# A change to a kernel

A Trainium2 kernel in Tile for eight cores. Each change is traced through the code before it is run; then its result is given, and at the end why.

## The inputs

From the reference program:

~~~python
kernel_name = 'mk_cond_seq_d1_seqx_r2_a3c5b6'
~~~

The reference program's inputs, by name, type and shape, before any split over the cores:

~~~text
x: bfloat16 [2, 2048, 576]
cond_1152: bfloat16 [2, 576]
L0_cond_w_mod: bfloat16 [576, 3456]
L0_cond_b_mod: bfloat16 [3456]
L0_cond_w_qkv: bfloat16 [576, 1728]
L0_cond_b_qkv: bfloat16 [1728]
L0_cond_g_q: bfloat16 [36]
L0_cond_g_k: bfloat16 [36]
L0_cond_w_proj: bfloat16 [576, 576]
L0_cond_b_proj: bfloat16 [576]
L0_cond_w1: bfloat16 [576, 2304]
L0_cond_b1: bfloat16 [2304]
L0_cond_w2: bfloat16 [2304, 576]
L0_cond_b2: bfloat16 [576]
~~~

## The kernel

This version passes the check below. Parts that the changes do not touch are left out, as marked.

~~~python
import concourse.bass as bass
import concourse.tile as tile
from concourse import mybir
from concourse.kernels.custom_comms import mesh
from concourse.masks import make_identity
BF = mybir.dt.bfloat16
F32 = mybir.dt.float32
AF = mybir.ActivationFunctionType
ALU = mybir.AluOpType
AX = mybir.AxisListType
GROUP = [list(range(8))]
EPS = 1e-6
H = 576
NT = 16
NS = 9
LIMIT = 70.0
def input_shard_spec():
    return {}
def kernel(tc, ins, outs):
    nc = tc.nc
    x = ins["x"]
    cond = ins["cond_1152"]
# ... lines 23 to 26 left out
    w1, b1 = ins["L0_cond_w1"], ins["L0_cond_b1"]
# ... lines 28 to 35 left out
    cst = es.enter_context(tc.sbuf_pool(name="cst", bufs=1))
    wk = es.enter_context(tc.sbuf_pool(name="wk", bufs=2))
    pp1 = es.enter_context(tc.sbuf_pool(name="pp1", bufs=1))
    ov = es.enter_context(tc.sbuf_pool(name="ov", bufs=1))
    dr = es.enter_context(tc.tile_pool(name="dr", bufs=2, space=bass.MemoryType.DRAM))
    epool = es.enter_context(tc.sbuf_pool(name="ep", bufs=19))
    ps_s = es.enter_context(tc.psum_pool(name="ps_s", bufs=2))
    ps_av = es.enter_context(tc.psum_pool(name="ps_av", bufs=1))
    ps_bg = es.enter_context(tc.psum_pool(name="ps_bg", bufs=1))
    es.enter_context(tc.manual_schedule(engines={mybir.EngineType.PE, mybir.EngineType.Activation, mybir.EngineType.DVE, mybir.EngineType.Pool}))
    turn = [0]
    def bg_name(nm):
        if nm is None:
            turn[0] ^= 1
            nm = "bgA" if turn[0] else "bgB"
        return nm
    def bg_f32(nm=None):
        return ps_bg.tile([128, 512], F32, name=bg_name(nm))
    def bg_bf(nm=None):
        return ps_bg.tile([128, 1024], BF, name=bg_name(nm))
    nc.scalar.preload_act_table_set("natural_log_exp_and_others")
    c3 = cst.tile([3, H], BF, name="c3")
    nc.sync.dma_start(out=c3[0:2, :], in_=cond[:, :])
    nc.sync.dma_start(out=c3[2:3, :], in_=cond[bass.ds(bq, 1), :])
    wma = ov.tile([128, 5, 2 * H], BF, name="wma", offset=0)
    bmrow = cst.tile([1, 6 * H], BF, name="bmrow")
    nc.gpsimd.dma_start(out=bmrow[:, :], in_=b_mod[:].unsqueeze(0))
    def load_wma(eng, v):
        vs = slice(v * H, v * H + H)
        eng.dma_start(out=wma[:, 0:4, vs], in_=w_mod[0:512, vs].rearrange("(k p) c -> p k c", p=128))
        eng.dma_start(out=wma[0:64, 4, vs], in_=w_mod[512:576, vs])
    load_wma(nc.scalar, 1)
    xt = ov.tile([128, NT, H], BF, name="xt", offset=20736)
    xT = ov.tile([128, 5, 2048], BF, name="xT", offset=43776)
    def load_x(t0, t1):
        nc.sync.dma_start(
            out=xt[:, t0:t1, :],
            in_=x[bass.ds(bq, 1), t0 * 128 : t1 * 128, :].rearrange("o (t p) f -> p (o t) f", p=128),
        )
    def load_xT(a, b):
        for k in range(5):
            f0 = k * 128 if k < 4 else H - 128
            nc.sync.dma_start_transpose(
                out=xT[:, k, a:b], in_=x[bass.ds(bq, 1), a:b, f0 : f0 + 128].rearrange("o t f -> (o t) f")
            )
    wraw = ov.tile([128, 5, 432], BF, name="wraw", offset=11520)
    brow = cst.tile([1, 432], BF, name="brow")
    for part in range(3):
        cs = slice(part * 144, part * 144 + 144)
# ... lines 85 to 97 left out
    gg = cst.tile([128, 2], BF, name="gg")
    nc.gpsimd.memset(gg[:], 1.0)
    ident = cst.tile([128, 128], BF, name="ident")
    make_identity(nc, ident[:])
    ones = cst.tile([128, 128], BF, name="ones")
    nc.gpsimd.memset(ones[:], 1.0)
    mhalf = cst.tile([128, 16], F32, name="mhalf")
    nc.gpsimd.memset(mhalf[:], -0.5)
    vaug = cst.tile([128, NT, 4, 48], BF, name="vaug")
    nc.gpsimd.memset(vaug[:, :, :, 36:48], 1.0)
    qns = []
    for half in range(2):
        nc.gpsimd.dma_start(out=gg[half * 64 : half * 64 + 36, 0:1], in_=g_q[:].unsqueeze(1))
        nc.gpsimd.dma_start(out=gg[half * 64 : half * 64 + 36, 1:2], in_=g_k[:].unsqueeze(1))
    epsv = cst.tile([128, 1], F32, name="epsv")
    nc.gpsimd.memset(epsv[:], EPS)
    eps36 = cst.tile([128, 1], F32, name="eps36")
    nc.gpsimd.memset(eps36[:], 36.0 * EPS)
    grow = cst.tile([1, 2, 36], BF, name="grow")
    nc.gpsimd.dma_start(out=grow[:, 0, :], in_=g_q[:].unsqueeze(0))
    nc.gpsimd.dma_start(out=grow[:, 1, :], in_=g_k[:].unsqueeze(0))
    negm = cst.tile([128, NT, 4], BF, name="negm")
    nc.gpsimd.memset(negm[:], 0.0)
    gvec = cst.tile([128, 1], F32, name="gvec")
    nc.gpsimd.memset(gvec[:], 1.0)
    for i in range(4):
        q = cst.tile([128, 2, 8, 64], BF, name=f"qn{i}")
# ... lines 125 to 127 left out
    def rsqrt(t, src, eps):
        nc.scalar.activation(t, src, AF.Ln, bias=eps[:])
        nc.scalar.activation(t, t, AF.Exp, scale=-0.5)
    KP = [128, 128, 128, 128, 64]
# ... lines 132 to 134 left out
    cT = cst.tile([128, 5, 4], F32, name="cT")
    eT = cst.tile([128, 5, 4], F32, name="eT")
    siluT = cst.tile([128, 5, 4], BF, name="siluT")
    siluM = cst.tile([128, 5, 128], BF, name="siluM")
# ... lines 139 to 143 left out
    nc.vector.reciprocal(out=eT[:], in_=eT[:])
    nc.vector.tensor_tensor(out=siluT[:], in0=cT[:], in1=eT[:], op=ALU.mult)
    gsq = cst.tile([1, 36], F32, name="gsq")
    gmax = cst.tile([1, 1], F32, name="gmax")
    flag = cst.tile([1, 1], mybir.dt.int32, name="flag")
# ... lines 149 to 152 left out
    wc = ov.tile([128, 5, 432], BF, name="wc", offset=15840)
    wmean = cst.tile([128, 5, 8], F32, name="wmean")
# ... lines 155 to 166 left out
    for half in range(2):
        sl = slice(half * 64, half * 64 + 36)
        nc.gpsimd.tensor_tensor(out=gvec[sl], in0=gg[sl, 0:1], in1=gg[sl, 1:2], op=ALU.mult)
        nc.gpsimd.tensor_scalar(out=gvec[sl], in0=gvec[sl], scalar1=6.0, scalar2=None, op0=ALU.mult)
    rst = cst.tile([128, NT], F32, name="rst")
    smv = cst.tile([128, NT, 2], F32, name="smv")
    def stats(t0, t1):
        for t in range(t0, t1):
            st = wk.tile([128, 2, 6], F32, name="st")
            for hf in range(2):
                nc.vector.bn_stats(out=st[:, hf, :], in_=xt[:, t, hf * 288 : hf * 288 + 288])
            nc.vector.bn_aggr(out=smv[:, t, :], in_=st[:, :, :])
    def stats_r(t0, t1):
        rsqrt(rst[:, t0:t1], smv[:, t0:t1, 1], epsv)
    sjunk = cst.tile([128, H], BF, name="sjunk")
    sacc = cst.tile([128, 2, 2], F32, name="sacc")
    def stats_act(t0):
        for i in range(2):
            nc.scalar.activation(sjunk[:], xt[:, t0 + i, :], AF.Copy, accum_out=sacc[:, 0, i : i + 1])
        nc.scalar.activation(sacc[:, 0, :], sacc[:, 0, :], AF.Copy, scale=-1.0 / H)
        for i in range(2):
            nc.scalar.activation(
                sjunk[:], xt[:, t0 + i, :], AF.Square, bias=sacc[:, 0, i : i + 1], accum_out=sacc[:, 1, i : i + 1]
            )
        r = rst[:, t0 : t0 + 2]
        nc.scalar.activation(r, sacc[:, 1, :], AF.Ln, bias=epsv[:], scale=1.0 / H)
        nc.scalar.activation(r, r, AF.Exp, scale=-0.5)
# ... lines 194 to 209 left out
    sc1 = cst.tile([128, 5], F32, name="sc1")
    shb = cst.tile([128, 5], F32, name="shb")
    ssM = cst.tile([128, 2, 5, 128], BF, name="ssM")
# ... lines 213 to 219 left out
    ncs = cst.tile([128, 432], F32, name="ncs")
    nc.vector.tensor_scalar(out=ncs[:], in0=pcs[:, 0:432], scalar1=-1.0 / H, scalar2=None, op0=ALU.mult)
    wq = cst.tile([128, 5, 432], BF, name="wq")
    nc.gpsimd.memset(wq[0:64, 4, :], 0.0)
    wsc = cst.tile([128, 432], F32, name="wsc")
    nc.gpsimd.tensor_scalar(out=wsc[:], in0=wc[:, 3, :], scalar1=sc1[:, 3:4], scalar2=None, op0=ALU.mult)
    nc.gpsimd.tensor_tensor(out=wq[:, 3, :], in0=wsc[:], in1=ncs[:], op=ALU.add)
    def scale_w(s):
        sl = slice(0, 128) if s < 4 else slice(64, 128)
        nc.vector.scalar_tensor_tensor(
            out=wq[sl, s, :], in0=wc[sl, s, :], scalar=sc1[sl, s : s + 1], in1=ncs[sl], op0=ALU.mult, op1=ALU.add
        )
# ... lines 232 to 243 left out
    bias = cst.tile([128, 432], F32, name="bias")
    bmean = cst.tile([128, 8], F32, name="bmean")
    nc.vector.tensor_copy(bias[:], pb[:, 0:432])
    nc.vector.tensor_reduce(
        out=bmean[:], in_=bias[:, 0:288].rearrange("p (h d) -> p h d", d=36), axis=AX.X, op=ALU.add
    )
    nc.vector.tensor_scalar(out=bmean[:], in0=bmean[:], scalar1=-1.0 / 36.0, scalar2=None, op0=ALU.mult)
    nc.vector.tensor_tensor(
        out=bias[:, 0:288].rearrange("p (h d) -> p h d", d=36),
        in0=bias[:, 0:288].rearrange("p (h d) -> p h d", d=36),
        in1=bmean[:].unsqueeze(2).to_broadcast([128, 8, 36]),
        op=ALU.add,
    )
    for b in range(2):
        nc.gpsimd.tensor_copy(
            siluM[:, :, b * 64 : b * 64 + 64], siluT[:, :, b : b + 1].to_broadcast([128, 5, 64])
        )
    qT = cst.tile([128, 2, 2048], BF, name="qT")
    kT = cst.tile([128, 2, 2048], BF, name="kT")
    qks, sss = {}, {}
    def qkv_a(m, us=(0, 1)):
        if m not in qks:
            qks[m] = [wk.tile([128, 2, 288], BF, name="qk", bufs=4), None]
        qk = qks[m][0]
        for u in us:
            t = 2 * m + u
            if m == 0:
                pq = ps_av.tile([128, 512], F32, name="accB" if u else "accA")
            else:
                pq = bg_f32()
            for i, s in enumerate((0, 1, 2, 4, 3)):
                nc.tensor.matmul(
                    pq[:, 0:432],
                    lhsT=xT[:, s, t * 128 : t * 128 + 128],
# ... lines 278 to 281 left out
            nc.vector.scalar_tensor_tensor(
# ... lines 283 to 285 left out
                in1=bias[:, 0:288],
                op0=ALU.mult,
                op1=ALU.add,
            )
            nc.scalar.activation(
                vaug[:, t, :, 0:36],
                pq[:, 288:432].rearrange("p (h d) -> p h d", d=36),
                AF.Copy,
                scale=rst[:, t : t + 1],
            )
        if 1 not in us:
            return
        sq = wk.tile([128, 2, 288], BF, name="sq")
        nc.vector.tensor_tensor(out=sq[:], in0=qk[:], in1=qk[:], op=ALU.mult)
        qks[m][1] = sq
    def qkv_b(m):
        qk, sq = qks[m]
        ss = wk.tile([128, 16], F32, name="ss")
        nc.vector.tensor_reduce(
            out=ss[:], in_=sq[:].rearrange("p u (h d) -> p (u h) d", d=36), axis=AX.X, op=ALU.add
        )
        rsqrt(ss[:], ss[:], eps36)
        sss[m] = ss
    def qkv_c(m):
        qk, sq = qks[m]
        nc.gpsimd.tensor_copy(qns[m % 4][:, :, 0:4, 36], negm[:, 2 * m : 2 * m + 2, :])
        (nc.vector if m < 2 else nc.gpsimd).tensor_tensor(
            out=qns[m % 4][:].rearrange("p u h e -> p (u h) e")[:, :, 0:36],
            in0=qk[:].rearrange("p u (h d) -> p (u h) d", d=36),
            in1=sss[m][:].unsqueeze(2).to_broadcast([128, 16, 36]),
            op=ALU.mult,
        )
    def qkt(m, strided=True):
        qn = qns[m % 4]
        pt = bg_bf()
        for u in range(2):
            for g in range(4):
                nc.tensor.transpose(
                    pt[:, (g * 2 + u) * 128 : (g * 2 + u) * 128 + 128],
                    qn[:, u, 2 * g : 2 * g + 2, :].rearrange("p h e -> p (h e)"),
                    ident[:],
                )
        tok = slice(m * 256, m * 256 + 256)
        nc.vector.tensor_scalar(
            out=qT[:, :, tok]
            if not strided
            else qT[:, :, (m // 2) * 512 : (m // 2) * 512 + 512].rearrange("p g (j i) -> p g j i", j=4)[
                :, :, :, (m % 2) * 64 : (m % 2) * 64 + 64
# ... lines 334 to 338 left out
            scalar2=None,
            op0=ALU.mult,
        )
        nc.scalar.activation(kT[:, :, tok], pt[:, 512:1024].rearrange("p (g t) -> p g t", g=2), AF.Copy)
    w1s = ov.tile([128, 5, 18 * 128], BF, name="w1s", offset=20736)
    w2s = ov.tile([128, 18, H], BF, name="w2s", offset=0)
    wps = cst.tile([72, 8, H], BF, name="wps")
    gm = {}
    def late_loads():
        nc.sync.dma_start(out=wps[:], in_=w_proj[:, :].rearrange("(k p) c -> p k c", p=72))
        nc.sync.dma_start(out=w1s[:, 0:4, :], in_=w1[0:512, :].rearrange("(k p) c -> p k c", p=128))
        nc.sync.dma_start(out=w1s[0:64, 4, :], in_=w1[512:576, :])
        nc.sync.dma_start(out=w1s[64:65, 4, :], in_=b1[:].unsqueeze(0))
    def late_loads2():
        nc.sync.dma_start(out=w2s[:], in_=w2[:, :].rearrange("(k p) c -> p k c", p=128))
    wmb = {}
    def load_mod(v):
        wmb[v] = ov.tile([128, 5, H], BF, name=f"wmb{v}", offset=(0, 5760, 0, 11520)[v - 2])
        nc.sync.dma_start(
            out=wmb[v][:, 0:4, :], in_=w_mod[0:512, v * H : v * H + H].rearrange("(k p) c -> p k c", p=128)
        )
        nc.sync.dma_start(out=wmb[v][0:64, 4, :], in_=w_mod[512:576, v * H : v * H + H])
    def mod_units(v, nm=None):
        gm[v] = cst.tile([128, H], F32, name=f"gm{v}")
        t = gm[v]
        for n in range(2):
            p = bg_f32(nm)
            ns = slice(n * 288, n * 288 + 288)
            for k in range(6):
                nc.tensor.matmul(
                    p[:, 0:288],
                    lhsT=siluM[0 : KP[k], k, :] if k < 5 else ones[0:1, :],
                    rhs=wmb[v][0 : KP[k], k, ns] if k < 5 else bmrow[0:1, v * H + n * 288 : v * H + n * 288 + 288],
                    start=(k == 0),
                    stop=(k == 5),
                )
                if k == 2:
                    yield
            nc.vector.tensor_scalar(
                out=t[:, ns], in0=p[:, 0:288], scalar1=1.0 if v == 4 else 0.0, scalar2=None, op0=ALU.add
            )
            yield
    gbp = cst.tile([128, H], F32, name="gbp")
    gb2 = cst.tile([128, H], F32, name="gb2")
# ... lines 383 to 385 left out
    def load_bias(v, bvec):
        bbs[v] = pp1.tile([128, H], BF, name=f"bb{v}")
        nc.sync.dma_start(out=bbs[v][:], in_=bvec[:].unsqueeze(0).to_broadcast([128, H]))
    def bias_vec(v, dst):
        nc.vector.tensor_tensor(out=dst[:], in0=bbs[v][:], in1=gm[v][:], op=ALU.mult)
    def emit_s(c, pair, kt):
        S = ps_s.tile([128, 2, 512], F32, name="S")
        for h in range(2):
            sl = slice(h * 64, h * 64 + 64)
            nc.tensor.matmul(
                S[:, h, :],
                lhsT=kT[sl, pair, kt * 128 : kt * 128 + 128],
                rhs=qT[sl, pair, c * 512 : c * 512 + 512],
                start=True,
                stop=True,
            )
        E = epool.tile([128, 2, 512], BF, name="E")
        nc.scalar.activation(E[:], S[:], AF.Exp)
        return E
    acc = {}
    def emit_av(c, pair, kt, E):
        if kt == 0:
            acc[pair] = ps_av.tile([128, 512], F32, name="accB" if pair else "accA")
        a = acc[pair][:, 0:384].rearrange("p (s e) -> p s e", e=48)
        for h in range(2):
            for j in range(4):
                nc.tensor.matmul(
                    a[:, h * 4 + j, :],
                    lhsT=E[:, h, j * 128 : j * 128 + 128],
                    rhs=vaug[:, kt, 2 * pair + h, :],
                    start=(kt == 0 and h == 0 and j == 0),
                    stop=(kt == NT - 1),
                    skip_group_check=True,
                )
    O = {}
    def finish_unit(c, pair):
        if pair == 0:
            O[c] = wk.tile([128, 4, 4, 36], BF, name="O")
        a = acc[pair][:, 0:384].rearrange("p (s e) -> p s e", e=48)
        t = wk.tile([128, 8, 36], F32, name="ot")
        r = wk.tile([128, 8], F32, name="orr")
        nc.vector.reciprocal(out=r[:], in_=a[:, :, 36])
        nc.vector.tensor_tensor(
            out=t[:], in0=a[:, :, 0:36], in1=r[:].unsqueeze(2).to_broadcast([128, 8, 36]), op=ALU.mult
        )
        nc.vector.tensor_tensor(
            out=O[c][:, :, 2 * pair : 2 * pair + 2, :].rearrange("p j h d -> p h j d"),
            in0=t[:].rearrange("p (h j) d -> p h j d", h=2),
            in1=bias[:, 288 + pair * 72 : 288 + pair * 72 + 72]
            .rearrange("p (h d) -> p h d", h=2)
            .unsqueeze(2)
            .to_broadcast([128, 2, 4, 36]),
            op=ALU.add,
        )
    def exchange(c):
        rc = wk.tile([128, 4, 2, 72], BF, name="rc")
        if c == 0:
            nc.gpsimd.tensor_copy(rc[:, 0, 0, 0:20].rearrange("p (k t) -> p k t", k=5), xT[:, :, 511::512])
        mesh.tile_mesh_alltoall_device(
            tc,
            rc[:].rearrange("p j g d -> p (j g d)"),
            O[c][:].rearrange("p j h d -> p (j h d)"),
            "R (S a) f -> S (R a) f",
            replica_groups=GROUP,
        )
        return rc
    def load_res(c):
        xo = wk.tile([128, H], BF, name="xo")
        for b in range(2):
            nc.sync.dma_start(
                out=xo[b * 64 : b * 64 + 64, :],
                in_=x[b, c * 512 : (c + 1) * 512, :]
                .rearrange("(s p) f -> s p f", s=8)[bass.ds(pid, 1)]
                .rearrange("s p f -> (s p) f"),
            )
        xos[c] = xo
    def comp_res(c):
        r = wk.tile([128, H], F32, name="xr")
        nc.vector.tensor_tensor(out=r[:], in0=xos[c][:], in1=gbp[:], op=ALU.add)
        xr[c] = r
    saved = {}
    x2 = cst.tile([128, 5, 128], BF, name="x2T")
    nc.gpsimd.memset(x2[64:65, 4, :], 1.0)
    KX = [128, 128, 128, 128, 65]
    def warm(n):
        S = ps_s.tile([128, 2, 512], F32, name="S")
        for _ in range(n):
            nc.tensor.matmul(S[:, 0, :], lhsT=ones[:], rhs=kT[:, 0, 0:512], start=True, stop=True)
    def mlp2_units(c):
        hT, yb = saved[c]
        zo = pp1.tile([128, H], BF, name="zo")
        z = ov.tile([128, H], F32, name="z", offset=50688)
        for n in range(2):
            ns = slice(n * 288, n * 288 + 288)
            pz = bg_f32("bgA")
            for f in range(18):
                nc.tensor.matmul(
                    pz[:, 0:288], lhsT=hT[:, f, :], rhs=w2s[:, f, ns], start=(f == 0), stop=(f == 17)
                )
                if f % 3 == 2:
                    if f == 17:
                        nc.vector.tensor_tensor(out=z[:, ns], in0=pz[:, 0:288], in1=gm[5][:, ns], op=ALU.mult)
                        nc.gpsimd.tensor_tensor(out=zo[:, ns], in0=z[:, ns], in1=yb[:, ns], op=ALU.add)
                        if n == 1:
                            send_out(c, zo)
                    yield
    def first_fill():
        yield from mod_units(4, "bgA")
        yield from mod_units(3, "bgA")
        yield from mod_units(5, "bgA")
        late_loads2()
    def post(c, rc):
        tail = c == 3
        filler = mlp2_units(c - 1) if c else first_fill()
        def fill(n, dummies=0):
            for _ in range(n):
                next(filler, None)
                if tail and dummies:
                    warm(dummies)
                yield
        if c == 0:
            bias_vec(2, gbp)
        comp_res(c)
        yield from fill(4, 2)
        pt = bg_bf("bgB")
        for j in range(4):
            for g in range(2):
                nc.tensor.transpose(pt[0:72, (g * 4 + j) * 128 : (g * 4 + j) * 128 + 128], rc[:, j, g, :], ident[:])
        oT = pp1.tile([72, 2, 4, 2, 16, 4], BF, name="oT")
        for g in range(2):
            nc.vector.tensor_copy(
                oT[:, g, :, :, :, :].rearrange("p h b a j -> p j b h a"),
                pt[0:72, g * 512 : g * 512 + 512].rearrange("p (j b h a) -> p j b h a", j=4, b=2, h=4),
            )
        yield
        yield from fill(2)
        y = ov.tile([128, H], F32, name="y", offset=43776)
        st = wk.tile([128, 2, 6], F32, name="st2")
        mv = wk.tile([128, 2], F32, name="mv2")
        rs = wk.tile([128, 1], F32, name="rs2")
        for n in range(2):
            pp = bg_f32("bgB")
            ns = slice(n * 288, n * 288 + 288)
            for i in range(8):
                nc.tensor.matmul(
                    pp[:, 0:288],
                    lhsT=oT[:, i % 2, i // 2, :, :, :].rearrange("p b a j -> p (b a j)"),
                    rhs=wps[:, i, ns],
                    start=(i == 0),
                    stop=(i == 7),
                )
                if i in (2, 5):
                    yield
            nc.vector.tensor_tensor(out=y[:, ns], in0=pp[:, 0:288], in1=gm[2][:, ns], op=ALU.mult)
            nc.vector.tensor_tensor(out=y[:, ns], in0=y[:, ns], in1=xr[c][:, ns], op=ALU.add)
            nc.vector.bn_stats(out=st[:, n, :], in_=y[:, ns])
            yield
            if n == 0:
                yield from fill(1)
        nc.vector.bn_aggr(out=mv[:], in_=st[:])
        nc.gpsimd.tensor_scalar(out=rs[:], in0=mv[:, 1:2], scalar1=EPS, scalar2=None, op0=ALU.add)
        nc.gpsimd.tensor_tensor(out=rs[:], in0=rs[:], in1=mhalf[:, 0:1], op=ALU.pow)
        xm = ov.tile([128, H], F32, name="xm", offset=46080)
        xn = pp1.tile([128, H], BF, name="xn")
        nc.vector.scalar_tensor_tensor(
            out=xm[:], in0=y[:], scalar=mv[:, 0:1], in1=gm[4][:], op0=ALU.subtract, op1=ALU.mult
        )
        yield from fill(1, 3)
        nc.vector.scalar_tensor_tensor(
            out=xn[:], in0=xm[:], scalar=rs[:], in1=gm[3][:], op0=ALU.mult, op1=ALU.add
        )
        yield from fill(4, 2)
        if c == 0:
            bias_vec(5, gb2)
        yb = ov.tile([128, H], F32, name="yb", offset=48384)
        nc.gpsimd.tensor_tensor(out=yb[:], in0=y[:], in1=gb2[:], op=ALU.add)
        px = bg_bf("bgB")
        for k in range(5):
            w = 128 if k < 4 else 64
            nc.tensor.transpose(px[0:w, k * 128 : k * 128 + 128], xn[:, k * 128 : k * 128 + w], ident[:])
        nc.vector.tensor_copy(x2[:, 0:4, :].rearrange("p s t -> p (s t)"), px[:, 0:512])
        nc.vector.tensor_copy(x2[0:64, 4, :], px[0:64, 512:640])
        yield
        yield from fill(30)
        hT = ov.tile([128, 18, 128], BF, name="hT", offset=52992)
        saved[c] = (hT, yb)
        if tail:
            mlp_tail(c, hT, yb)
            return
        hu = ov.tile([128, 18, 128], BF, name="hu", offset=57600)
        def gelu_pre(f0, f1):
            h = hT[:, f0:f1, :]
            w = hu[:, f0:f1, :]
            nc.vector.tensor_tensor(out=w, in0=h, in1=h, op=ALU.mult)
            nc.vector.tensor_scalar(
                out=w, in0=w, scalar1=0.7978845608 * 0.044715, scalar2=0.7978845608, op0=ALU.mult, op1=ALU.add
            )
            nc.vector.tensor_tensor(out=w, in0=w, in1=h, op=ALU.mult)
        def gelu_act(f0, f1):
            w = hu[:, f0:f1, :]
            nc.scalar.activation(w, w, AF.Tanh)
        def gelu_post(f0, f1):
            h = hT[:, f0:f1, :]
            w = hu[:, f0:f1, :]
            nc.vector.tensor_scalar(out=w, in0=w, scalar1=0.5, scalar2=0.5, op0=ALU.mult, op1=ALU.add)
            nc.vector.tensor_tensor(out=h, in0=h, in1=w, op=ALU.mult)
        jobs = {}
        for at, fn, f0, f1 in (
            (6, gelu_pre, 0, 8),
            (8, gelu_act, 0, 8),
            (10, gelu_post, 0, 8),
            (9, gelu_pre, 8, 12),
            (11, gelu_act, 8, 12),
            (12, gelu_post, 8, 12),
            (13, gelu_pre, 12, 18),
            (14, gelu_act, 12, 18),
            (16, gelu_post, 12, 18),
        ):
            jobs.setdefault(at, []).append((fn, f0, f1))
        i = 0
        u = 0
        for f in range(18):
            if f % 4 == 0:
                ph = bg_f32("bgB" if f % 8 == 0 else "bgA")
            q = f % 4
            for k in range(5):
                nc.tensor.matmul(
                    ph[:, q * 128 : q * 128 + 128],
                    lhsT=w1s[0 : KX[k], k, f * 128 : f * 128 + 128],
                    rhs=x2[0 : KX[k], k, :],
                    start=(k == 0),
                    stop=(k == 4),
                    skip_group_check=True,
                )
                i += 1
                if f % 4 == 3 and k == 4 or f == 17 and k == 4:
                    f0 = f - q
                    nc.vector.tensor_copy(
                        hT[:, f0 : f + 1, :].rearrange("p f t -> p (f t)"), ph[:, 0 : (q + 1) * 128]
                    )
                if i % 7 == 0 or i == 90:
                    u += 1
                    for fn, f0, f1 in jobs.pop(u, []):
                        fn(f0, f1)
                    if i < 90:
                        yield
        while jobs:
            yield
            u += 1
            for fn, f0, f1 in jobs.pop(u, []):
                fn(f0, f1)
    def mlp_tail(c, hT, yb):
        groups = [(0, 4), (4, 8), (8, 12), (12, 16), (16, 18)]
        def bank(g):
            if g < 2:
                return ps_av.tile([128, 512], F32, name="accB" if g else "accA")
            if g < 4:
                return ps_s.tile([128, 2, 512], F32, name="S")[:, 0, :]
            return bg_f32("bgB")
        for g, (f0, f1) in enumerate(groups):
            ph = bank(g)
            for f in range(f0, f1):
                for k in range(5):
                    nc.tensor.matmul(
                        ph[:, (f - f0) * 128 : (f - f0) * 128 + 128],
                        lhsT=w1s[0 : KX[k], k, f * 128 : f * 128 + 128],
                        rhs=x2[0 : KX[k], k, :],
                        start=(k == 0),
                        stop=(k == 4),
                        skip_group_check=True,
                    )
            nc.scalar.activation(
                hT[:, f0:f1, :].rearrange("p f t -> p (f t)"), ph[:, 0 : (f1 - f0) * 128], AF.Gelu_apprx_tanh
            )
        z = ov.tile([128, H], F32, name="z", offset=50688)
        for n in range(2):
            ns = slice(n * 288, n * 288 + 288)
            pz = bg_f32("bgA") if n == 0 else ps_av.tile([128, 512], F32, name="accA")
            for f in range(18):
                nc.tensor.matmul(
                    pz[:, 0:288], lhsT=hT[:, f, :], rhs=w2s[:, f, ns], start=(f == 0), stop=(f == 17)
                )
            zo = pp1.tile([128, 288], BF, name=f"zt{n}")
            nc.vector.tensor_tensor(out=z[:, ns], in0=pz[:, 0:288], in1=gm[5][:, ns], op=ALU.mult)
            nc.vector.tensor_tensor(out=zo[:], in0=z[:, ns], in1=yb[:, ns], op=ALU.add)
            every = ov.tile([128, 8, 288], BF, name=f"every{n}", offset=20736 + n * 4608)
            mesh.tile_mesh_allgather_device(tc, every[:], zo[:], "R p f -> S p R f", replica_groups=GROUP)
            for b in range(2):
                (nc.scalar if b else nc.sync).dma_start(
                    out=out[b, c * 512 : (c + 1) * 512, ns].rearrange("(s p) f -> p s f", s=8),
                    in_=every[b * 64 : b * 64 + 64, :, :],
                )
    def send_out(c, zo):
        every = dr.tile([8, 128 * H], BF, name="every")
        mesh.tile_mesh_allgather_device(
            tc,
            every[:].rearrange("r (p f) -> (r p) f", f=H),
            zo[:],
            "R p f -> S (R p) f",
            replica_groups=GROUP,
        )
        for b in range(2):
            nc.sync.dma_start(
                out=out[b, c * 512 : (c + 1) * 512, :].rearrange("(s p) f -> s (p f)", s=8),
                in_=every[:, b * 64 * H : (b + 1) * 64 * H],
            )
    def true_max():
# ... lines 693 to 699 left out
        for t in range(NT):
            mx = wk.tile([128, 4, 2], F32, name="mx")
            for h in range(4):
                sl = slice((h % 2) * 64, (h % 2) * 64 + 64)
                for i in range(2):
                    S = ps_s.tile([128, 2, 512], F32, name="S")
                    for j in range(2):
                        nc.tensor.matmul(
                            S[:, j, :],
                            lhsT=qT[sl, h // 2, t * 128 : t * 128 + 128],
                            rhs=kT[sl, h // 2, (2 * i + j) * 512 : (2 * i + j) * 512 + 512],
                            start=True,
                            stop=True,
                        )
                    nc.vector.tensor_reduce(
                        out=mx[:, h, i : i + 1], in_=S[:].rearrange("p j k -> p (j k)"), axis=AX.X, op=ALU.max
                    )
            nc.vector.tensor_tensor(out=mx[:, :, 0], in0=mx[:, :, 0], in1=mx[:, :, 1], op=ALU.max)
            nc.vector.tensor_scalar(out=negm[:, t, :], in0=mx[:, :, 0], scalar1=-1.0, scalar2=None, op0=ALU.mult)
    LAG = 2
    bgq = deque()
    avq = deque()
    held = []
    state = {"n": 0}
    def run_bg():
        while bgq:
            try:
                next(bgq[0])
                return
            except StopIteration:
                bgq.popleft()
    def drain_av(age, limit):
        k = 0
        while avq and k < limit and state["n"] - avq[0][0] >= age:
            _, c, pair, kt, E = avq.popleft()
            emit_av(c, pair, kt, E)
            k += 1
            if kt == NT - 1:
                finish_unit(c, pair)
                if pair == 1:
                    bgq.append(post(c, exchange(c)))
    def step(c, pair, kt, hold=False):
        E = emit_s(c, pair, kt)
        (held if hold else avq).append((state["n"], c, pair, kt, E))
        drain_av(LAG, 4 if len(avq) > 8 else 2)
        run_bg()
        state["n"] += 1
    load_mod(2)
    load_x(8, 12)
# ... lines 749 to 774 left out
    for m in range(1, 8):
# ... lines 776 to 802 left out
        k = 0
        for kt in kts:
            for pair in range(2):
                for job in slots[k]:
                    job()
                k += 1
                step(0, pair, kt, hold=(pair == 1))
    avq.extend(held)
    for c in range(1, 4):
        load_res(c)
        for pair in range(2):
            for kt in range(NT):
                step(c, pair, kt)
    while avq:
        drain_av(0, 100)
    while bgq:
        run_bg()
    es.close()
~~~

## The check

Each version is built for the chip and then run in the instruction-level simulator with its race detector on. The run must end, and the outputs must be finite and agree with the reference within bounds. A version can fail by a data race, a semaphore race, a deadlock, NaN or inf, wrong values, a read of memory that it has not written, or a refusal by the build. The simulator fills memory that was never written with NaN and refuses most reads of bytes that still belong to an earlier tile. Tile gives a tile its slot at its first write; tiles of one tag take their slots in the order in which the code first writes them, while other ready work may be reordered; a deadlock over slots is found when the kernel is built. The race detector takes semaphore waits and drains, with what follows from them, as order. Queue order serves between TensorE's matmuls and transposes, except in the row-tile case below; on another engine it does not order a compute instruction's write after an earlier compute instruction's read, whatever the distance. It also counts as data races, when nothing orders them, two engines on one PSUM bank and 32-partition quadrant, reads included; two matmuls from different row tiles of one tiling mode into one bank and quadrant; and two Pool instructions in which different Q7 cores both read or both write the same 16 partitions, the cores being counted from each operand's start partition. A wait on an engine's compute instruction covers its earlier compute instructions. Most reads of SBUF or PSUM bytes last written under another tensor's name are refused, padding included.

## Change 1, to the kernel above

~~~diff
--- before.py
+++ after.py
@@ -340,15 +340,18 @@
             op0=ALU.mult,
         )
         nc.scalar.activation(kT[:, :, tok], pt[:, 512:1024].rearrange("p (g t) -> p g t", g=2), AF.Copy)
-    w1s = ov.tile([128, 5, 18 * 128], BF, name="w1s", offset=20736)
+    w1s = ov.tile([128, 10, 9 * 128], BF, name="w1s", offset=20736)
     w2s = ov.tile([128, 18, H], BF, name="w2s", offset=0)
     wps = cst.tile([72, 8, H], BF, name="wps")
     gm = {}
     def late_loads():
         nc.sync.dma_start(out=wps[:], in_=w_proj[:, :].rearrange("(k p) c -> p k c", p=72))
-        nc.sync.dma_start(out=w1s[:, 0:4, :], in_=w1[0:512, :].rearrange("(k p) c -> p k c", p=128))
-        nc.sync.dma_start(out=w1s[0:64, 4, :], in_=w1[512:576, :])
-        nc.sync.dma_start(out=w1s[64:65, 4, :], in_=b1[:].unsqueeze(0))
+        nc.gpsimd.memset(w1s[:, 9, :], 0.0)
+        for half in range(2):
+            sl = slice(half * 64, half * 64 + 64)
+            cs = slice(half * 1152, half * 1152 + 1152)
+            nc.sync.dma_start(out=w1s[sl, 0:9, :], in_=w1[:, cs].rearrange("(s p) c -> p s c", p=64))
+            nc.sync.dma_start(out=w1s[half * 64 : half * 64 + 1, 9, :], in_=b1[cs].unsqueeze(0))
     def late_loads2():
         nc.sync.dma_start(out=w2s[:], in_=w2[:, :].rearrange("(k p) c -> p k c", p=128))
     wmb = {}
@@ -405,32 +408,37 @@
     acc = {}
     def emit_av(c, pair, kt, E):
         if kt == 0:
-            acc[pair] = ps_av.tile([128, 512], F32, name="accB" if pair else "accA")
-        a = acc[pair][:, 0:384].rearrange("p (s e) -> p s e", e=48)
+            for key, nm in (("a", "accA"), ("b", "accB")):
+                t = ps_av.tile([128, 512], F32, name=nm)
+                acc[key] = t[:, 0:384].rearrange("p (s e) -> p s e", e=48)
         for h in range(2):
             for j in range(4):
-                nc.tensor.matmul(
-                    a[:, h * 4 + j, :],
-                    lhsT=E[:, h, j * 128 : j * 128 + 128],
-                    rhs=vaug[:, kt, 2 * pair + h, :],
-                    start=(kt == 0 and h == 0 and j == 0),
-                    stop=(kt == NT - 1),
-                    skip_group_check=True,
-                )
+                for half, key in ((0, "a"), (1, "b")):
+                    sl = slice(half * 64, half * 64 + 64)
+                    nc.tensor.matmul(
+                        acc[key][:, h * 4 + j, :],
+                        lhsT=E[sl, h, j * 128 : j * 128 + 128],
+                        rhs=vaug[sl, kt, 2 * pair + h, :],
+                        start=(kt == 0 and h == 0 and j == 0),
+                        stop=(kt == NT - 1),
+                        skip_group_check=True,
+                    )
     O = {}
     def finish_unit(c, pair):
         if pair == 0:
             O[c] = wk.tile([128, 4, 4, 36], BF, name="O")
-        a = acc[pair][:, 0:384].rearrange("p (s e) -> p s e", e=48)
-        t = wk.tile([128, 8, 36], F32, name="ot")
+        t = wk.tile([128, 8, 37], F32, name="ot")
         r = wk.tile([128, 8], F32, name="orr")
-        nc.vector.reciprocal(out=r[:], in_=a[:, :, 36])
-        nc.vector.tensor_tensor(
-            out=t[:], in0=a[:, :, 0:36], in1=r[:].unsqueeze(2).to_broadcast([128, 8, 36]), op=ALU.mult
-        )
-        nc.vector.tensor_tensor(
+        e = nc.vector if pair else nc.gpsimd
+        nc.vector.tensor_copy(t[:], acc["a"][:, :, 0:37])
+        nc.vector.tensor_tensor(out=t[:], in0=t[:], in1=acc["b"][:, :, 0:37], op=ALU.add)
+        nc.vector.reciprocal(out=r[:], in_=t[:, :, 36])
+        e.tensor_tensor(
+            out=t[:, :, 0:36], in0=t[:, :, 0:36], in1=r[:].unsqueeze(2).to_broadcast([128, 8, 36]), op=ALU.mult
+        )
+        e.tensor_tensor(
             out=O[c][:, :, 2 * pair : 2 * pair + 2, :].rearrange("p j h d -> p h j d"),
-            in0=t[:].rearrange("p (h j) d -> p h j d", h=2),
+            in0=t[:, :, 0:36].rearrange("p (h j) d -> p h j d", h=2),
             in1=bias[:, 288 + pair * 72 : 288 + pair * 72 + 72]
             .rearrange("p (h d) -> p h d", h=2)
             .unsqueeze(2)
@@ -464,33 +472,42 @@
         nc.vector.tensor_tensor(out=r[:], in0=xos[c][:], in1=gbp[:], op=ALU.add)
         xr[c] = r
     saved = {}
-    x2 = cst.tile([128, 5, 128], BF, name="x2T")
-    nc.gpsimd.memset(x2[64:65, 4, :], 1.0)
-    KX = [128, 128, 128, 128, 65]
     def warm(n):
         S = ps_s.tile([128, 2, 512], F32, name="S")
         for _ in range(n):
-            nc.tensor.matmul(S[:, 0, :], lhsT=ones[:], rhs=kT[:, 0, 0:512], start=True, stop=True)
+            for u in range(2):
+                sl = slice(u * 64, u * 64 + 64)
+                nc.tensor.matmul(S[:, u, :], lhsT=ones[sl, :], rhs=kT[sl, 0, 0:512], start=True, stop=True)
+    ORDER = [(u, f) for f in range(9) for u in range(2)]
     def mlp2_units(c):
         hT, yb = saved[c]
         zo = pp1.tile([128, H], BF, name="zo")
         z = ov.tile([128, H], F32, name="z", offset=50688)
         for n in range(2):
             ns = slice(n * 288, n * 288 + 288)
-            pz = bg_f32("bgA")
-            for f in range(18):
-                nc.tensor.matmul(
-                    pz[:, 0:288], lhsT=hT[:, f, :], rhs=w2s[:, f, ns], start=(f == 0), stop=(f == 17)
-                )
-                if f % 3 == 2:
-                    if f == 17:
-                        nc.vector.tensor_tensor(out=z[:, ns], in0=pz[:, 0:288], in1=gm[5][:, ns], op=ALU.mult)
-                        nc.gpsimd.tensor_tensor(out=zo[:, ns], in0=z[:, ns], in1=yb[:, ns], op=ALU.add)
-                        if n == 1:
-                            send_out(c, zo)
+            pz = [bg_f32("bgA"), bg_f32("bgB")]
+            for i, (v, f) in enumerate(ORDER):
+                for u in range(2):
+                    sl = slice(u * 64, u * 64 + 64)
+                    nc.tensor.matmul(
+                        pz[u][:, 0:288],
+                        lhsT=hT[sl, v, f, :],
+                        rhs=w2s[sl, v * 9 + f, ns],
+                        start=(i == 0),
+                        stop=(i == 17),
+                    )
+                if i in (3, 7, 11, 14):
                     yield
+            nc.vector.tensor_copy(z[:, ns], pz[0][:, 0:288])
+            nc.vector.tensor_tensor(out=z[:, ns], in0=z[:, ns], in1=pz[1][:, 0:288], op=ALU.add)
+            nc.gpsimd.tensor_tensor(out=z[:, ns], in0=z[:, ns], in1=gm[5][:, ns], op=ALU.mult)
+            nc.gpsimd.tensor_tensor(out=zo[:, ns], in0=z[:, ns], in1=yb[:, ns], op=ALU.add)
+            if n == 1:
+                send_out(c, zo)
+            yield
     def first_fill():
         yield from mod_units(4, "bgA")
+        yield
         yield from mod_units(3, "bgA")
         yield from mod_units(5, "bgA")
         late_loads2()
@@ -505,8 +522,8 @@
                 yield
         if c == 0:
             bias_vec(2, gbp)
+        yield from fill(5, 1)
         comp_res(c)
-        yield from fill(4, 2)
         pt = bg_bf("bgB")
         for j in range(4):
             for g in range(2):
@@ -518,13 +535,13 @@
                 pt[0:72, g * 512 : g * 512 + 512].rearrange("p (j b h a) -> p j b h a", j=4, b=2, h=4),
             )
         yield
-        yield from fill(2)
+        yield
         y = ov.tile([128, H], F32, name="y", offset=43776)
         st = wk.tile([128, 2, 6], F32, name="st2")
         mv = wk.tile([128, 2], F32, name="mv2")
         rs = wk.tile([128, 1], F32, name="rs2")
         for n in range(2):
-            pp = bg_f32("bgB")
+            pp = bg_f32("bgB" if n else "bgA")
             ns = slice(n * 288, n * 288 + 288)
             for i in range(8):
                 nc.tensor.matmul(
@@ -534,139 +551,155 @@
                     start=(i == 0),
                     stop=(i == 7),
                 )
-                if i in (2, 5):
+                if i == 3:
                     yield
             nc.vector.tensor_tensor(out=y[:, ns], in0=pp[:, 0:288], in1=gm[2][:, ns], op=ALU.mult)
             nc.vector.tensor_tensor(out=y[:, ns], in0=y[:, ns], in1=xr[c][:, ns], op=ALU.add)
             nc.vector.bn_stats(out=st[:, n, :], in_=y[:, ns])
             yield
-            if n == 0:
-                yield from fill(1)
         nc.vector.bn_aggr(out=mv[:], in_=st[:])
         nc.gpsimd.tensor_scalar(out=rs[:], in0=mv[:, 1:2], scalar1=EPS, scalar2=None, op0=ALU.add)
         nc.gpsimd.tensor_tensor(out=rs[:], in0=rs[:], in1=mhalf[:, 0:1], op=ALU.pow)
         xm = ov.tile([128, H], F32, name="xm", offset=46080)
-        xn = pp1.tile([128, H], BF, name="xn")
+        xn = ov.tile([128, 9, 2, 64], BF, name="xn", offset=62208)
         nc.vector.scalar_tensor_tensor(
             out=xm[:], in0=y[:], scalar=mv[:, 0:1], in1=gm[4][:], op0=ALU.subtract, op1=ALU.mult
         )
-        yield from fill(1, 3)
+        yield from fill(1 if c else 4, 2)
         nc.vector.scalar_tensor_tensor(
-            out=xn[:], in0=xm[:], scalar=rs[:], in1=gm[3][:], op0=ALU.mult, op1=ALU.add
-        )
-        yield from fill(4, 2)
+            out=xn[:, :, 0, :],
+            in0=xm[:].rearrange("p (s e) -> p s e", e=64),
+            scalar=rs[:],
+            in1=gm[3][:].rearrange("p (s e) -> p s e", e=64),
+            op0=ALU.mult,
+            op1=ALU.add,
+        )
+        nc.vector.tensor_copy(xn[:, :, 1, :], xn[:, :, 0, :])
+        yield from fill(4, 1)
         if c == 0:
+            yield from filler
             bias_vec(5, gb2)
         yb = ov.tile([128, H], F32, name="yb", offset=48384)
         nc.gpsimd.tensor_tensor(out=yb[:], in0=y[:], in1=gb2[:], op=ALU.add)
-        px = bg_bf("bgB")
-        for k in range(5):
-            w = 128 if k < 4 else 64
-            nc.tensor.transpose(px[0:w, k * 128 : k * 128 + 128], xn[:, k * 128 : k * 128 + w], ident[:])
-        nc.vector.tensor_copy(x2[:, 0:4, :].rearrange("p s t -> p (s t)"), px[:, 0:512])
-        nc.vector.tensor_copy(x2[0:64, 4, :], px[0:64, 512:640])
-        yield
-        yield from fill(30)
-        hT = ov.tile([128, 18, 128], BF, name="hT", offset=52992)
+        x2 = pp1.tile([128, NS, 128], BF, name="x2T")
+        for lo, hi in ((0, 5), (5, 9)):
+            px = bg_bf("bgB" if lo else "bgA")
+            for s in range(lo, hi):
+                nc.tensor.transpose(
+                    px[:, (s - lo) * 128 : (s - lo) * 128 + 128],
+                    xn[:, s, :, :].rearrange("p u e -> p (u e)"),
+                    ident[:],
+                )
+            nc.vector.tensor_copy(x2[:, lo:hi, :].rearrange("p s t -> p (s t)"), px[:, 0 : (hi - lo) * 128])
+            if not tail:
+                yield
+        hT = ov.tile([128, 2, 9, 128], BF, name="hT", offset=52992)
         saved[c] = (hT, yb)
         if tail:
-            mlp_tail(c, hT, yb)
+            mlp_tail(c, x2, hT, yb)
             return
-        hu = ov.tile([128, 18, 128], BF, name="hu", offset=57600)
+        hu = ov.tile([128, 2, 9, 128], BF, name="hu", offset=57600)
         def gelu_pre(f0, f1):
-            h = hT[:, f0:f1, :]
-            w = hu[:, f0:f1, :]
+            h = hT[:, :, f0:f1, :]
+            w = hu[:, :, f0:f1, :]
             nc.vector.tensor_tensor(out=w, in0=h, in1=h, op=ALU.mult)
             nc.vector.tensor_scalar(
                 out=w, in0=w, scalar1=0.7978845608 * 0.044715, scalar2=0.7978845608, op0=ALU.mult, op1=ALU.add
             )
             nc.vector.tensor_tensor(out=w, in0=w, in1=h, op=ALU.mult)
         def gelu_act(f0, f1):
-            w = hu[:, f0:f1, :]
+            w = hu[:, :, f0:f1, :]
             nc.scalar.activation(w, w, AF.Tanh)
         def gelu_post(f0, f1):
-            h = hT[:, f0:f1, :]
-            w = hu[:, f0:f1, :]
+            h = hT[:, :, f0:f1, :]
+            w = hu[:, :, f0:f1, :]
             nc.vector.tensor_scalar(out=w, in0=w, scalar1=0.5, scalar2=0.5, op0=ALU.mult, op1=ALU.add)
             nc.vector.tensor_tensor(out=h, in0=h, in1=w, op=ALU.mult)
-        jobs = {}
-        for at, fn, f0, f1 in (
-            (6, gelu_pre, 0, 8),
-            (8, gelu_act, 0, 8),
-            (10, gelu_post, 0, 8),
-            (9, gelu_pre, 8, 12),
-            (11, gelu_act, 8, 12),
-            (12, gelu_post, 8, 12),
-            (13, gelu_pre, 12, 18),
-            (14, gelu_act, 12, 18),
-            (16, gelu_post, 12, 18),
-        ):
-            jobs.setdefault(at, []).append((fn, f0, f1))
-        i = 0
-        u = 0
-        for f in range(18):
-            if f % 4 == 0:
-                ph = bg_f32("bgB" if f % 8 == 0 else "bgA")
-            q = f % 4
-            for k in range(5):
-                nc.tensor.matmul(
-                    ph[:, q * 128 : q * 128 + 128],
-                    lhsT=w1s[0 : KX[k], k, f * 128 : f * 128 + 128],
-                    rhs=x2[0 : KX[k], k, :],
-                    start=(k == 0),
-                    stop=(k == 4),
-                    skip_group_check=True,
-                )
-                i += 1
-                if f % 4 == 3 and k == 4 or f == 17 and k == 4:
-                    f0 = f - q
-                    nc.vector.tensor_copy(
-                        hT[:, f0 : f + 1, :].rearrange("p f t -> p (f t)"), ph[:, 0 : (q + 1) * 128]
-                    )
-                if i % 7 == 0 or i == 90:
-                    u += 1
-                    for fn, f0, f1 in jobs.pop(u, []):
-                        fn(f0, f1)
-                    if i < 90:
-                        yield
-        while jobs:
-            yield
-            u += 1
-            for fn, f0, f1 in jobs.pop(u, []):
-                fn(f0, f1)
-    def mlp_tail(c, hT, yb):
-        groups = [(0, 4), (4, 8), (8, 12), (12, 16), (16, 18)]
-        def bank(g):
-            if g < 2:
-                return ps_av.tile([128, 512], F32, name="accB" if g else "accA")
-            if g < 4:
-                return ps_s.tile([128, 2, 512], F32, name="S")[:, 0, :]
-            return bg_f32("bgB")
-        for g, (f0, f1) in enumerate(groups):
-            ph = bank(g)
-            for f in range(f0, f1):
-                for k in range(5):
+        after = {
+            3: [(gelu_pre, 0, 4)],
+            5: [(gelu_act, 0, 4)],
+            6: [(gelu_post, 0, 4)],
+            7: [(gelu_pre, 4, 8)],
+        }
+        for f in range(9):
+            q = f % 2
+            if q == 0:
+                ph = [bg_f32("bgA"), bg_f32("bgB")]
+            for s in range(10):
+                for u in range(2):
+                    sl = slice(u * 64, u * 64 + 64)
                     nc.tensor.matmul(
-                        ph[:, (f - f0) * 128 : (f - f0) * 128 + 128],
-                        lhsT=w1s[0 : KX[k], k, f * 128 : f * 128 + 128],
-                        rhs=x2[0 : KX[k], k, :],
-                        start=(k == 0),
-                        stop=(k == 4),
+                        ph[u][:, q * 128 : q * 128 + 128],
+                        lhsT=w1s[sl, s, f * 128 : f * 128 + 128],
+                        rhs=x2[sl, s, :] if s < 9 else ones[sl, :],
+                        start=(s == 0),
+                        stop=(s == 9),
                         skip_group_check=True,
                     )
-            nc.scalar.activation(
-                hT[:, f0:f1, :].rearrange("p f t -> p (f t)"), ph[:, 0 : (f1 - f0) * 128], AF.Gelu_apprx_tanh
-            )
+            if q or f == 8:
+                for u in range(2):
+                    nc.vector.tensor_copy(
+                        hT[:, u, f - q : f + 1, :].rearrange("p f t -> p (f t)"), ph[u][:, 0 : q * 128 + 128]
+                    )
+            yield
+            for fn, f0, f1 in after.get(f, []):
+                fn(f0, f1)
+            if q:
+                yield
+        gelu_act(4, 8)
+        gelu_pre(8, 9)
+        yield
+        gelu_act(8, 9)
+        gelu_post(4, 8)
+        yield
+        gelu_post(8, 9)
+    def mlp_tail(c, x2, hT, yb):
+        for f0, f1 in ((0, 4), (4, 8), (8, 9)):
+            if f0 < 8:
+                S = ps_s.tile([128, 2, 512], F32, name="S")
+                ph = [S[:, 0, :], S[:, 1, :]]
+            else:
+                ph = [ps_av.tile([128, 512], F32, name=nm) for nm in ("accA", "accB")]
+            for f in range(f0, f1):
+                for s in range(10):
+                    for u in range(2):
+                        sl = slice(u * 64, u * 64 + 64)
+                        nc.tensor.matmul(
+                            ph[u][:, (f - f0) * 128 : (f - f0) * 128 + 128],
+                            lhsT=w1s[sl, s, f * 128 : f * 128 + 128],
+                            rhs=x2[sl, s, :] if s < 9 else ones[sl, :],
+                            start=(s == 0),
+                            stop=(s == 9),
+                            skip_group_check=True,
+                        )
+            for u in range(2):
+                nc.scalar.activation(
+                    hT[:, u, f0:f1, :].rearrange("p f t -> p (f t)"),
+                    ph[u][:, 0 : (f1 - f0) * 128],
+                    AF.Gelu_apprx_tanh,
+                )
         z = ov.tile([128, H], F32, name="z", offset=50688)
         for n in range(2):
             ns = slice(n * 288, n * 288 + 288)
-            pz = bg_f32("bgA") if n == 0 else ps_av.tile([128, 512], F32, name="accA")
-            for f in range(18):
-                nc.tensor.matmul(
-                    pz[:, 0:288], lhsT=hT[:, f, :], rhs=w2s[:, f, ns], start=(f == 0), stop=(f == 17)
-                )
-            zo = pp1.tile([128, 288], BF, name=f"zt{n}")
-            nc.vector.tensor_tensor(out=z[:, ns], in0=pz[:, 0:288], in1=gm[5][:, ns], op=ALU.mult)
+            if n == 0:
+                pz = [bg_f32("bgA"), bg_f32("bgB")]
+            else:
+                S = ps_s.tile([128, 2, 512], F32, name="S")
+                pz = [S[:, 0, :], S[:, 1, :]]
+            for i, (v, f) in enumerate(ORDER):
+                for u in range(2):
+                    sl = slice(u * 64, u * 64 + 64)
+                    nc.tensor.matmul(
+                        pz[u][:, 0:288],
+                        lhsT=hT[sl, v, f, :],
+                        rhs=w2s[sl, v * 9 + f, ns],
+                        start=(i == 0),
+                        stop=(i == 17),
+                    )
+            zo = ov.tile([128, 288], BF, name=f"zt{n}", offset=57600 + n * 576)
+            nc.scalar.activation(z[:, ns], pz[0][:, 0:288], AF.Copy)
+            nc.vector.tensor_tensor(out=z[:, ns], in0=z[:, ns], in1=pz[1][:, 0:288], op=ALU.add)
+            nc.vector.tensor_tensor(out=z[:, ns], in0=z[:, ns], in1=gm[5][:, ns], op=ALU.mult)
             nc.vector.tensor_tensor(out=zo[:], in0=z[:, ns], in1=yb[:, ns], op=ALU.add)
             every = ov.tile([128, 8, 288], BF, name=f"every{n}", offset=20736 + n * 4608)
             mesh.tile_mesh_allgather_device(tc, every[:], zo[:], "R p f -> S p R f", replica_groups=GROUP)
@@ -720,7 +753,7 @@
     bgq = deque()
     avq = deque()
     held = []
-    state = {"n": 0}
+    state = {"n": 0, "hold": 0}
     def run_bg():
         while bgq:
             try:
@@ -730,6 +763,8 @@
                 bgq.popleft()
     def drain_av(age, limit):
         k = 0
+        if state["n"] < state["hold"]:
+            return
         while avq and k < limit and state["n"] - avq[0][0] >= age:
             _, c, pair, kt, E = avq.popleft()
             emit_av(c, pair, kt, E)
@@ -738,6 +773,7 @@
                 finish_unit(c, pair)
                 if pair == 1:
                     bgq.append(post(c, exchange(c)))
+                state["hold"] = state["n"] + 2
     def step(c, pair, kt, hold=False):
         E = emit_s(c, pair, kt)
         (held if hold else avq).append((state["n"], c, pair, kt, E))
@@ -814,6 +850,7 @@
             for kt in range(NT):
                 step(c, pair, kt)
     while avq:
+        state["hold"] = 0
         drain_av(0, 100)
     while bgq:
         run_bg()
~~~

### Trace

1. Hunks in order.
- `w1s` becomes `[128, 10, 1152]` at offset 20736. Row block 9 is zeroed by Pool, then weights and bias arrive by DMA, in two 64-partition halves.
- `emit_av` splits each matmul into row tiles 0 and 64, into `accA` and `accB`, for both pairs.
- `finish_unit` sums the two banks through `t` `[128, 8, 37]`. For pair 0 the last two operations go to Pool.
- `x2` leaves `cst`. `warm` and `mlp2_units` use two row tiles. `first_fill` gains a yield.
- `post` has new fill counts, `comp_res` moves later, `xn` goes to `ov` at 62208, `x2` goes to `pp1`, `hT`/`hu` are `[128, 2, 9, 128]`, and there is a new GELU schedule.
- `mlp_tail` uses S, acc and bg banks, with `zt` at 57600.
- `drain_av` gains `hold`.

2. `w1s` layout. Size is 10·1152·2 = 23040 bytes, the same as 5·2304·2, so it ends at 43776 as before. `w1[:, cs].rearrange("(s p) c -> p s c", p=64)` gives 9 blocks of 64 rows, shape [64, 9, 1152], equal to `w1s[sl, 0:9, :]`. Is block 9 fully written? `memset(w1s[:, 9, :], 0.0)` covers all partitions; b1 then lands on partitions 0 and 64. The second write overlaps the first, so Tile orders the DMA after the memset. The matmul with `ones[sl, :]` adds one bias row and 63 zeros. The memset sits in Pool's fixed order and may wait for `xt`. The call of `late_loads` is left out; `xt` is read only by the stats functions, whose visible results feed qkv. No printed line makes those depend on a later Pool instruction.

3. `emit_av` banks. Do two row tiles meet in one bank? Half 0 always writes `acc["a"]` (`accA`), half 1 always `acc["b"]` (`accB`). K=64 operands `E[sl]` and `vaug[sl]` start on the same partition, 0 or 64. For kt 0, h 0, j 0, each bank gets its own `start`, clearing the bank's bits; the other seven column groups find clear bits and overwrite, as the Trainium skill's PSUM page describes for one `first_mm` per bank. At kt 7 and 15 everything adds. Clean.

4. Slots of accA/accB (bufs=1). Pair 1's kt 0 now needs both banks that pair 0 used. `avq` is FIFO, and `held` is appended only after all pair-0 entries, so `finish_unit(c, 0)` is emitted before pair 1's kt 0. The DVE copy and add that release the banks precede it. `qkv_a(0)` also used accB; chunk 0's qT covers m 0 and 1, so it must come before the first step. No cycle appears.

5. `finish_unit` operands. The copy and the add each have one PSUM input. Pool reads `t`, `r` and `bias`, all SBUF, so its ban on PSUM is respected. Column 36 of `t` is the denominator (vaug's ones). `(h j) d` splits 8 into 2·4, three free dims, as the DVE form had. All Pool operands start at partition 0.

6. E slots (bufs=19) under `hold`. Does the added stall overflow? With alternating pairs, step 31 leaves 16 held plus n=30: 17 live. Step 32 makes 18; it pops n=30 (kt 15), calls finish and sets hold=34, but the loop does not recheck hold, and pops three more: 14. Step 33 returns early: 15. Step 34: 16, pops 4, 12. Step 35: 9. Step 36: 6. Step 37: 7, pops the last held entry and n=32. The peak of 18 fits in 19. The last loop resets hold to 0 and drains 100, so it ends.

7. Filler counts, c > 0, now that `fill(30)` is gone. `mlp2_units` yields after i = 3, 7, 11, 14 and once at the end of each n: 10 in total. `post` calls 5 + 1 + 4 = 10. The tenth `next` runs past `send_out`, so old `yb`, `hT` and `z` are fully used before new `yb` and `hT` are made. The first 5 finish n=0, so bgA/bgB are free before `pt` and `pp`; from the sixth to the tenth no other bg tile is taken. An exact fit.

8. Filler counts, c = 0. `mod_units` yields 4 each. fill(5): gm[4] plus the extra yield. fill(4): gm[3] is complete before `xn`. fill(4): gm[5]. `yield from filler` runs `late_loads2` and ends, then `bias_vec(5, gb2)` reads a finished gm[5]. `xm` needs gm[4], done. `comp_res` still follows `bias_vec(2, gbp)`.

9. `xn` and `x2`. xn is 9·2·64·2 = 2304 bytes at 62208 to 64512; hu ends at 62208. It overlaps xT (ends 64256), whose last printed reader is in `exchange(0)`, before post(0). Both copies u=0 and u=1 are written before the transposes. `(u e)` gives 128 columns, so `x2[0:64]` and `x2[64:128]` hold the same 64 features. Five transposes need 640 of 1024 bf16 columns; indices 0–4 and 5–8 fill all nine blocks. ov grows by 256 bytes, while xn and the two zt tiles leave pp1 (2304) and x2T moves from 1280 to 2304. There is no net growth beyond `ot`'s few bytes.

10. MLP1 and GELU. Half u gives hidden columns u·1152 + f·128 in `ph[u]`, copied to `hT[:, u, f]`. `w2s[sl, v * 9 + f]` is the matching block. f=0,1 share a bank; f=1's start clears only bits, and f=0 is complete by then. f=8 (q=0) copies 128 columns. gelu_pre(0,4) comes after f=3's copies, (4,8) after f=7, (8,9) after f=8; act and post follow each pre. All nine blocks in both halves get all three stages.

11. MLP2. `hT[sl]` with `w2s[sl]` sums 64 rows per bank, u=0 in bgA and u=1 in bgB; DVE copies one and adds the other. `ORDER` visits all 18 (v, f), with start at i=0 and stop at 17.

12. Tail and `warm`. S banks: u=0 always the first, u=1 the second, matching `emit_s`, so even reader-less warm tiles never leave a bank to another row tile. Groups (0,4) and (4,8) take S, (8,9) takes accA/accB, idle by then. `zt` at 57600 and 58176 lies in c=2's hu region, dead after its last gelu_post. `every` at 20736 to 29952 overlaps w1s only after its last matmul. ACT writes z before DVE adds, a tracked dependency.

13. Rotation of `wk`. A middle post now takes about 33 units against 32 steps a chunk. post(0) starts near n=37, post(1) near 71, so comp_res(1) near 77 precedes load_res(3) at 96. rc and O have two slots, and rc(0) is consumed long before exchange(2).

14. Weighing. No fault was found. The riskiest new access is the pair of row tiles in `emit_av`, closed by `for half, key in ((0, "a"), (1, "b"))`, which gives each its own bank. Next is the exact count of ten fills, closed in step 7. Remaining doubt lies in the unseen placement of `late_loads` and its Pool memset. The forecast is that the version will pass.

Verdict before the run: it passes the check (chance of passing: 82 in 100).

### Result

The version passed the check.

## Why change 1 passed

A near version read memory that it had not written, or went out of bounds:

~~~text
concourse.bass_interp.WorkerFailure: Worker process crashed during simulation: 1 (exit code 1), 2 (exit code 1), 3 (exit code 1), 4 (exit code 1), 5 (exit code 1), 6 (exit code 1), 7 (exit code 1), 8 (exit code 1)
Worker 1 raised RuntimeError: Attempt to read data for sbuf tensor gm3_2763 (id: 218) accessed memory that's uninitialized
(The other workers' errors are in this exception's `raised`, and on stderr.)
~~~

From that version to this one:

~~~diff
--- before.py
+++ after.py
@@ -566,5 +566,5 @@
             out=xm[:], in0=y[:], scalar=mv[:, 0:1], in1=gm[4][:], op0=ALU.subtract, op1=ALU.mult
         )
-        yield from fill(1, 2)
+        yield from fill(1 if c else 4, 2)
         nc.vector.scalar_tensor_tensor(
             out=xn[:, :, 0, :],
~~~

The easiest place to break is the first `post`, where `first_fill` must have built the modulation rows before `post` uses them. `mod_units` yields four times: at `k == 2` and after the `tensor_scalar`, for each of two halves.

In `post(0)`, `fill(5, 1)` spends four pulls on `gm[4]` and one on the added bare `yield`. `fill(1 if c else 4, 2)` then makes pulls 6 to 9, exactly the four of `mod_units(3, "bgA")`. Both halves of `gm[3]` are therefore issued before the operation with `in1=gm[3][:].rearrange("p (s e) -> p s e", e=64)`. The last `fill(4, 1)` gives the four pulls of `gm[5]`, and `yield from filler` runs `late_loads2()`.

The near version had `fill(1, 2)` for every chunk. Pull 6 alone creates the tile and issues matmuls for `k` 0 to 2, so the dictionary entry exists but no byte of it is written. Its message says just that: the read of `gm3_2763` "accessed memory that's uninitialized". Tile orders a read after writes already issued; a write issued later cannot feed it. This rule follows from the code's issue order, and the message confirms it.

For later chunks one pull is right: 5 + 1 + 4 equals the ten yields of `mlp2_units`.

On a chip. No chip run of this version is shown, and a pass in the simulator leaves that open.

The trace in hindsight. Step 8 decided it: "gm[3] is complete before `xn`" is the order that the near version lacked. Step 7's ten pulls recount correctly.

Step 13 is off: "post(1) near 71". `post(0)` yields 36 times (5+2+4+4+4+2+13+2), so from n=37 the next post starts at 73, and `comp_res(1)` comes at 78, one past the trace's "near 77". It still precedes `load_res(3)` at 96, so the conclusion stands. This count assumes that `bgq` holds nothing else, which left-out lines could alter.

Step 2 rested on the left-out call of `late_loads`. The pass settles that doubt and the bank use of `emit_av` for the simulator only. The last step named `emit_av` as the riskiest access, though the shown failure lay in the fill count.

To carry over. When a change re-times a generator that issues work between another routine's steps, count its yields up to each consumer separately for the first chunk and for later ones: a tile that already exists may still have no issued write.
